# A change to a kernel

A Trainium2 kernel in raw Bass. Each change is traced through the code before it is run; then its result is given, and at the end why.

## The inputs

From the reference program:

~~~python
kernel_name = 'mk_cond_seq_d4_seqx_r4_6dd6c8'
~~~

The reference program's inputs, by name, type and shape:

~~~text
x: float32 [8, 256, 288]
cond_1152: float32 [8, 288]
L0_cond_w_adaln: float32 [288, 1728]
L0_cond_b_adaln: float32 [1728]
L0_cond_w_qkv: float32 [288, 864]
L0_cond_b_qkv: float32 [864]
L0_cond_w_proj: float32 [288, 288]
L0_cond_b_proj: float32 [288]
L0_cond_w_gate: float32 [288, 4]
L0_cond_w1: float32 [4, 288, 1152]
L0_cond_b1: float32 [4, 1152]
L0_cond_w2: float32 [4, 1152, 288]
L0_cond_b2: float32 [4, 288]
L1_cond_qkv_w: float32 [288, 864]
L1_cond_qkv_b: float32 [864]
L1_cond_proj_w: float32 [288, 288]
L1_cond_proj_b: float32 [288]
L1_cond_fc1_w: float32 [288, 1152]
L1_cond_fc1_b: float32 [1152]
L1_cond_fc2_w: float32 [1152, 288]
L1_cond_fc2_b: float32 [288]
L1_cond_ada_w: float32 [288, 1728]
L1_cond_ada_b: float32 [1728]
L2_cond_W_qkv: float32 [288, 864]
L2_cond_b_qkv: float32 [864]
L2_cond_W_proj: float32 [288, 288]
L2_cond_b_proj: float32 [288]
L2_cond_W_fc1: float32 [288, 1152]
L2_cond_b_fc1: float32 [1152]
L2_cond_W_fc2: float32 [1152, 288]
L2_cond_b_fc2: float32 [288]
L2_cond_W_ada: float32 [288, 1728]
L2_cond_b_ada: float32 [1728]
L3_cond_P: float32 [288, 64]
L3_cond_W: float32 [2016, 288]
L3_cond_b: float32 [2016]
~~~

## The kernel

This version passes the check below. Parts that the changes do not touch are left out, as marked.

~~~python
from contextlib import ExitStack
import numpy as np
import concourse.bass as bass
from concourse import mybir
F32 = mybir.dt.float32
F16 = mybir.dt.float16
ALU = mybir.AluOpType
ACT = mybir.ActivationFunctionType
AX = mybir.AxisListType
B, T, C, NH, HD, HID, NE = 8, 256, 288, 16, 18, 1152, 4
NT = B * T // 128
WS = 64.0
QS = float(HD) ** -0.5
EPS = 1e-6
D = 64
NSQ = 12
# ... lines 17 to 23 stand in the diff
    if x is None:
        return
    if isinstance(x, list):
# ... lines 27 to 30 left out
class Step(dict):
    def __init__(self, kind, sem, first, value, fields):
        super().__init__(fields)
        self.kind, self.sem, self.first, self.value, self.end = kind, sem, first, value, 0.0
    def at(self, k):
        return (self.sem, self.first + k)
# ... lines 37 to 41 left out
class Ring:
    def __init__(self, items):
        self.items, self.free = items, [[] for _ in items]
    def take(self):
        i = min((i for i, f in enumerate(self.free) if f is not None), key=lambda i: ends(self.free[i]))
        last, self.free[i] = self.free[i], None
        return i, self.items[i], last
    def held(self):
        return all(f is None for f in self.free)
class Waits:
    def __init__(self, engine):
        self.engine, self.seen = engine, {}
    def wait_ge(self, *events):
        top = {}
        for x in flat(list(events)):
            sem, value = x if isinstance(x, tuple) else (x.sem, x.value)
            if self.seen.get(id(sem), 0) < value and (id(sem) not in top or top[id(sem)][1] < value):
                top[id(sem)] = (sem, value)
        for sem, value in top.values():
            self.seen[id(sem)] = value
            self.engine.wait_ge(sem, value)
# ... lines 63 to 68 left out
        free = sorted((f for f in ring.free if f is not None), key=ends)
# ... lines 70 to 76 left out
def slot(ring):
    return slots(ring, 1)
def two(ring):
    return slots(ring, 2)
def part(g, n):
    for _ in range(n):
# ... lines 83 to 87 left out
    for _ in g:
        pass
def program(nc, I, out, scr_ada, scr_v, scr_o, scr_w1, scr_w2):
    ctx = ExitStack()
    with ctx:
        def sb(name, shape, dt=F32):
            return ctx.enter_context(nc.sbuf_tensor(name, shape, dt))
# ... lines 95 to 100 left out
        pe, dve, act, pool, sp = (Lane(n) for n in ("pe", "dve", "act", "pool", "sp"))
        newest = [0.0]
        def do(lane, kind, cost, raises=None, incs=1, **fields):
            name = raises or kind
            s = sem(name)
            st = Step(kind, s, counts[name], counts[name] + incs, fields)
            counts[name] += incs
            lane.clock = max(lane.clock, max((ends(v) for v in fields.values() if isinstance(v, (Step, list))), default=0.0) + LAT) + cost
            st.end = lane.clock + (LANDS.get(kind, 2.2) if incs >= 16 else FILL if lane is pe else 0.0)
            newest[0] = max(newest[0], st.end)
            lane.steps.append(st)
            return st
        def sooner(before, *choices):
            at = ends(before)
            return min(choices, key=lambda x: max(x[0].clock, at) + x[1])
        def mm_cost(n, cols, wide=1):
# ... lines 117 to 123 left out
        XT = sb("XT", [128, 5, NT * 128], F16)
        W1 = sb("W1", [128, 5, HID], F16)
        W2 = sb("W2", [128, 19, C], F16)
        WQ = sb("WQ", [128, 5, 3 * C], F16)
# ... lines 128 to 136 stand in the diff
        QT = [sb(f"QT{i}", [128, 8, 256], F16) for i in range(2)]
        KT = [sb(f"KT{i}", [128, 8, 256], F16) for i in range(2)]
# ... lines 139 to 144 left out
        TM = [sb(f"TM{i}", [128, C]) for i in range(2)]
        ONES = sb("ONES", [128, 128], F16)
        CT = sb("CT", [96, 3, B])
        CS = sb("CS", [96, 3, 32])
        PLUS = sb("PLUS", [96, 2])
        OSM = sb("OSM", [96, 2 * C])
        OS = [OSM[:, i * C:(i + 1) * C] for i in range(2)]
        IDF = sb("IDF", [128, 128])
        IDH = sb("IDH", [128, 128], F16)
# ... lines 154 to 159 left out
        NM = sb("NM", [128, 2, 2, 8], F16)
# ... lines 161 to 178 left out
        UT = sb("UT", [128, C])
        WU = sb("WU", [128, 5, D], F16)
        OT = sb("OT", [128, 4, 256])
# ... lines 182 to 204 left out
        YL = [over([2, C]) for _ in range(2)]
# ... lines 206 to 208 left out
        QF, KF = ([z[u][:, :, :].rearrange("p a b -> p (a b)") for u in range(2)] for z in (QT, KT))
        VF = [V32[u][:, :, :, :].rearrange("p a b c -> p (a b) c") for u in range(2)]
        Z = [STG[i][0:D, 0:256] for i in range(3)]
        MB = [STG[i][0:D, 256:256 + C] for i in range(3)]
        OUT = [STG[i][:, 544:544 + 2 * C].rearrange("p (a c) -> p a c", c=C) for i in range(3)]
        STG += [H[:, :, :, :].rearrange("p a b c -> p (a b c)")[:, 2304 * i:2304 * i + 2304].bitcast(F32) for i in range(4)]
# ... lines 215 to 221 stand in the diff
        TR = [[] for _ in range(NT)]
        consts = do(pool, "consts", 8.0, incs=1)
        xt_ones = do(dve, "xt_ones", 2.5)
        dconsts = do(dve, "dconsts", 2.0, after=consts)
        c_in = do(sp, "c_in", 0.1, incs=16)
        x_in = [do(act, "x_in", 0.1, incs=16, raises=f"x_in{q}", q=q) for q in range(4)]
        for t in range(NT):
            XW[t] = [x_in[t // 4]]
# ... lines 230 to 236 stand in the diff
                some = range(min(wide, total - k))
                yield from slots(rSTG, len(some))
                held = [rSTG.take() for _ in some]
                bufs = tuple(i for i, _, _ in held)
                ld = [do(sp, "cond_in", 0.1, raises=f"stg{i}", incs=16 + 16 * len(some) * (g == 0), bufs=bufs, g=g,
                         w=w_v[:, :, (k + g) * C:(k + g + 1) * C], bias=tuple(bias[(k + x) * C:(k + x + 1) * C] for x in some), free=free) for g, (i, _, free) in enumerate(held)]
                yield
                yield from slot(rP)
                _, j, pf = rP.take()
                m = do(pe, "cond_mm", mm_cost(3, C, 4), bufs=bufs, j=j, src=ld, silu=silu, free=pf)
                yield [m]
                o, _, of = rOS.take()
                a = do(dve, "cond_add", 0.45, bufs=bufs, j=j, o=o, plus=plus(k, len(some)), mm=m, src=ld, free=of)
                rP.free[j] = [a]
# ... lines 251 to 259 stand in the diff
            cond_done.append(stores)
        def split_cols(dst, before, w, cols, scales, bias, eager=False):
# ... lines 262 to 267 left out
            for blk in range(3):
# ... lines 269 to 271 left out
                i, ld = loads[blk]
                fin = []
                for a, b, s in scales:
                    if blk < 2:
                        x = do(act, "w_hi", 0.2 + (b - a) * 0.00085, dst=dst, blk=blk, a=a, b=b, scale=s, i=i, src=ld, free=before)
                        y = do(dve, "w_lo", 0.1 + (b - a) * 0.0011, dst=dst, blk=blk, a=a, b=b, scale=s, i=i, src=ld, hi=x, free=before)
# ... lines 278 to 287 stand in the diff
                    fin.append(do(dve, "w_zero", 0.45, dst=dst, cols=cols, free=before))
                rSTG.free[i] = fin
# ... lines 290 to 359 left out
        def hold(kind):
# ... lines 361 to 364 left out
            turns["now"] = turns["last"] = kind
        def release():
            turns["now"] = None
# ... lines 368 to 389 stand in the diff
                t = 2 * b + n
# ... lines 391 to 415 stand in the diff
            tok["v", b] = [do(sp, "tv_in", 0.1, raises=f"tv_in{u}", incs=32, u=u, b=b, src=o, free=v32_rd[u])]
            made = dict(q=[], k=[])
# ... lines 418 to 434 left out
        def maxima_tokens(b):
# ... lines 436 to 438 left out
            def maxima(first):
                for c in range(first, 4, 2):
                    yield from two(rP)
                    _, j, pf = rP.take()
                    _, j2, pf2 = rP.take()
# ... lines 444 to 460 left out
            mt_rd[0] = [t2]
            tok["qk", 1, b] = [made["q"], made["k"], t2]
# ... lines 463 to 480 stand in the diff
                tok["ind"] = [do(dve, "ind_on", 0.3, free=[*qb_rd])]
            wr_q, wr_k, wr_v, full_q, full_k = [], [], [], [], []
# ... lines 483 to 535 left out
        def maxima_rows(L, b):
# ... lines 537 to 540 left out
            def maxima(first):
                for c in range(first, 8, 2):
                    yield from two(rP)
                    _, j, pf = rP.take()
                    _, j2, pf2 = rP.take()
# ... lines 546 to 562 left out
            mt_rd[0] = [t2]
            tok["qk", L, b] = [wr_q, wr_k, t2]
# ... lines 565 to 578 stand in the diff
                rE1.free[i] = [m]
                return m
            yield from hold("exp")
            for c in range(5):
                if c < 4:
                    yield from two(rP)
                    _, j, pf = rP.take()
                    _, j2, pf2 = rP.take()
# ... lines 587 to 619 left out
        def settle_tokens(b):
# ... lines 621 to 643 left out
            rE1.free[raw] = list(outs)
            tok["o", 1, b] = outs
# ... lines 646 to 659 stand in the diff
            def exps(c, s, js, m, ef):
                tables("exp")
# ... lines 662 to 666 left out
            def av(g, s, j, jf, ready):
# ... lines 668 to 736 left out
        def finish(L, b):
# ... lines 738 to 744 stand in the diff
            ms_ = []
            for n in range(2):
# ... lines 747 to 761 left out
                rTM.free[k] = [p]
                XW[t], XR[t] = [p], []
# ... lines 764 to 771 stand in the diff
                    yield from slot(rP)
# ... lines 773 to 781 left out
        def gates(c4):
            lg = [tok["lg", t] for t in range(4 * c4, 4 * c4 + 4)]
            top = do(dve, "g_top", 0.45, incs=2, c=c4, lg=lg, free=tok.get("cw"))
# ... lines 785 to 985 left out
        def rotated(first):
# ... lines 987 to 989 left out
            for b in range(first, B, 2):
# ... lines 991 to 1016 left out
                rSTG.free[i] = [m, do(sp, "out", 0.1, raises=f"out{i}", incs=16, i=i, b=b, src=ds)]
                yield
# ... lines 1019 to 1025 stand in the diff
        class Stream:
            def __init__(self):
# ... lines 1028 to 1137 left out
        def bank(st):
            return P[st["j"]]
        def half(st):
# ... lines 1141 to 1152 stand in the diff
        def _(e):
            q = Waits(e)
            def products(o, pairs_, st):
                for k, (l, r) in enumerate(pairs_):
                    ins = e.matmul(o, l, r, start=k == 0, stop=k == len(pairs_) - 1)
# ... lines 1158 to 1163 stand in the diff
                    for g, i in enumerate(st["bufs"]):
                        ins = e.matmul(bank(st)[32 * g:32 * g + 32, 0:C], CS[:, k, :], STG[i][0:96, k * C:(k + 1) * C], start=k == 0, stop=k == 2,
                                       tile_position=(0, 32 * g))
                ins.then_inc(st.sem)
            def xb_T(st):
                (j, j2), y = st["js"], st["y"]
                q.wait_ge(consts, st["full"], st["free"])
                for n in range(2):
# ... lines 1172 to 1174 left out
                    ins = e.transpose(P[j2][0:32, 128 * n:128 * n + 128], y[:, n, 256:C], IDF[:, :])
                ins.then_inc(st.sem)
            def qkv_mm(st):
                q.wait_ge(st["x"], st["w"], st["free"])
                products(bank(st)[:, 0:C], rows_by(st["t"], WQ, st["s"] * C, (st["s"] + 1) * C), st)
            def tqk_T(st):
# ... lines 1181 to 1331 left out
            def u_T(st):
                q.wait_ge(st["src"], st["free"])
                for k in range(3):
                    src = UT[0:D, k * 128:(k + 1) * 128] if k < 2 else NP[:, :, :].rearrange("p a b -> p (a b)")
                    ins = e.transpose(bank(st)[:, k * D:(k + 1) * D], src, IDF[0:D, 0:D])
                ins.then_inc(st.sem)
            def m_mm(st):
                b = st["b"]
                sl = slice(64 * (b % 2), 64 * (b % 2) + 64)
                q.wait_ge(st["e"], st["u"], st["free"])
                e.matmul(bank(st)[0:D, 0:C], st["cur"][sl, b // 2, 1, :], UT[sl, :], start=True, stop=True).then_inc(st.sem)
            def zr_mm(st):
                b = st["b"]
                q.wait_ge(st["x"], st["u"], st["free"])
                products(bank(st)[0:D, 0:256], [(WU[:, w, :], XT[:, x, b * 256:(b + 1) * 256]) for x, w in PRODUCTS], st)
            def r_mm(st):
# ... lines 1348 to 1354 stand in the diff
                work[st.kind](st)
        @block.vector
        def _(e):
            q = Waits(e)
            def d_consts(st):
                q.wait_ge(consts)
# ... lines 1361 to 1380 left out
            def ones_rows(st):
# ... lines 1382 to 1388 left out
            def cond_add(st):
                n, plus = 32 * len(st["bufs"]), st["plus"]
                Bb = STG[st["bufs"][0]][0:n, 3 * C:4 * C]
                q.wait_ge(st["mm"], st["src"], st["free"])
                e.scalar_tensor_tensor(out=OS[st["o"]][0:n, :], in0=bank(st)[0:n, 0:C], scalar=0.0 if plus is None else PLUS[0:n, plus:plus + 1], in1=Bb,
                                       op0=ALU.add, op1=ALU.add).then_inc(st.sem)
            def w_lo(st):
                a, b, blk, v = st["a"], st["b"], st["blk"], STG[st["i"]]
                q.wait_ge(st["hi"], st["src"], st["free"])
# ... lines 1398 to 1407 stand in the diff
            def w2_lo(st):
# ... lines 1409 to 1411 left out
                q.wait_ge(st["hi"], st["src"], st["free"])
                e.scalar_tensor_tensor(out=l, in0=S, scalar=WS, in1=h, op0=ALU.mult, op1=ALU.subtract).then_inc(st.sem)
            def w2_blo(st):
                Sb = STG[st["i"]][:, 3 * C:4 * C]
                q.wait_ge(st["hi"], st["src"])
                e.scalar_tensor_tensor(out=W2[32:64, 18, :], in0=Sb[32:64, :], scalar=WS, in1=W2[32:64, 18, :], op0=ALU.mult, op1=ALU.subtract).then_inc(st.sem)
            def x_lo(st):
# ... lines 1419 to 1427 stand in the diff
                e.bn_stats(STS[st["w"]][:, st["n"], :], X[:, st["t"], :]).then_inc(st.sem)
            def ln_aggr(st):
# ... lines 1430 to 1443 stand in the diff
                z = QB[st["n"]]
                q.wait_ge(st["hi"])
                e.scalar_tensor_tensor(out=z[:, :, 18:36], in0=heads_of(st), scalar=1.0 / WS, in1=z[:, :, 0:18], op0=ALU.mult, op1=ALU.subtract).then_inc(st.sem)
            def k_lo(st):
                z = KB[st["n"]]
                q.wait_ge(st["hi"])
# ... lines 1450 to 1499 left out
            def top(st):
# ... lines 1501 to 1511 left out
            def av_norm(st):
                n = st["n"]
                q.wait_ge(st["src"], st["rec"], st["free"])
                e.tensor_tensor(YO[:, n, :].rearrange("p (h d) -> p h d", d=HD), turned_heads(st)[:, :, 0:HD],
# ... lines 1516 to 1522 stand in the diff
            def gate_views(st):
                return [LG[:, 4 * st["c"]:4 * st["c"] + 4, :], CWA[:, 4 * st["c"]:4 * st["c"] + 4, :], CWM[:, :, :]]
# ... lines 1525 to 1603 left out
                q.wait_ge(st["src"], st["at"], (st.sem, st.first) if st.first else None)
# ... lines 1605 to 1653 left out
            def u_out(st):
                ps = bank(st)
# ... lines 1656 to 1661 left out
            def wu_lo(st):
                p3 = bank(st)[:, 0:3 * D].rearrange("p (k n) -> p k n", k=3)
                q.wait_ge(st["hi"])
                e.scalar_tensor_tensor(out=WU[:, 3:5, :], in0=p3[:, 0:2, :], scalar=WS, in1=WU[:, 0:2, :], op0=ALU.mult, op1=ALU.subtract).then_inc(st.sem)
                e.scalar_tensor_tensor(out=WU[64:128, 2, :], in0=p3[64:128, 2, :], scalar=WS, in1=WU[64:128, 2, :], op0=ALU.mult, op1=ALU.subtract).then_inc(st.sem)
                q.wait_ge(st.at(2))
                e.memset(WU[96:128, 2, :], 0.0).then_inc(st.sem)
# ... lines 1669 to 1676 stand in the diff
                        v_rows=v_rows, n_low=n_low, n_first=n_first, n_copy=n_copy, p_add=p_add, p_copy=p_copy, z_out=z_out, u_out=u_out, wu_lo=wu_lo, r_add=r_add)
            for st in dve.steps:
                work[st.kind](st)
        @block.scalar
        def _(e):
            q = Waits(e)
            def xin(st):
                k = 4 * st["q"]
                e.dma_start(X[:, k:k + 4, :], x_v[:, k:k + 4, :]).then_inc(st.sem, 16)
            def silu_(st):
                q.wait_ge(st["src"], st["zero"])
                e.activation(CS[:, :, 0:B], CT[:, :, :], ACT.Silu).then_inc(st.sem)
            def w_hi(st):
                a, b = st["a"], st["b"]
                q.wait_ge(st["src"], st["free"])
                e.activation(st["dst"][:, st["blk"], a:b], STG[st["i"]][:, a:b], ACT.Copy, scale=st["scale"]).then_inc(st.sem)
            def w_hi3(st):
                a, b, z = st["a"], st["b"], st["rows"]
                q.wait_ge(st["src"], st["free"])
                e.activation(st["dst"][0:z, 2, a:b], STG[st["i"]][0:z, a:b], ACT.Copy, scale=st["scale"]).then_inc(st.sem)
            def w_bias(st):
                a, b = st["a"], st["b"]
                q.wait_ge(st["lo"])
                e.activation(st["dst"][96:97, 2, a:b], STG[st["i"]][96:97, a:b], ACT.Copy, scale=st["scale"]).then_inc(st.sem)
            def w2_hi(st):
                c = st["c"]
                q.wait_ge(st["src"], st["free"])
                e.activation(W2[:, 6 * c:6 * c + 5:2, :], STG[st["i"]][:, 0:3 * C].rearrange("p (m n) -> p m n", m=3), ACT.Copy, scale=WS).then_inc(st.sem)
# ... lines 1705 to 1716 stand in the diff
                e.activation(YL[w][:, 0, :], X[:, 2 * b, :], ACT.Identity, scale=RSS[w][:, 1, 0:1], bias=RSS[w][:, 0, 0:1])
                e.activation(YL[w][:, 1, :], X[:, 2 * b + 1, :], ACT.Identity, scale=RSS[w][:, 1, 1:2], bias=RSS[w][:, 0, 1:2]).then_inc(st.sem)
            def tv(st):
                q.wait_ge(st["src"], st["free"])
                e.activation(V1[:, st["n"], :], bank(st)[:, 0:C], ACT.Copy, scale=1.0 / WS).then_inc(st.sem)
# ... lines 1722 to 1785 left out
            def wu_hi(st):
                q.wait_ge(st["src"])
                e.activation(WU[:, 0:3, :], bank(st)[:, 0:3 * D].rearrange("p (k n) -> p k n", k=3), ACT.Copy, scale=WS).then_inc(st.sem)
            def m_out(st):
                q.wait_ge(st["src"], st["free"])
                e.activation(MB[st["i"]], bank(st)[0:D, 0:C], ACT.Copy).then_inc(st.sem)
# ... lines 1792 to 1798 stand in the diff
                work[st.kind](st)
        @block.gpsimd
        def _(e):
            q = Waits(e)
            s_fill = sem("fill")
            def consts_(st):
# ... lines 1805 to 1821 left out
            def ln_eps(st):
# ... lines 1823 to 1825 left out
                e.tensor_scalar(RSS[w][:, 0, :], MVS[w][:, :, 1], EPS, None, ALU.add).then_inc(st.sem)
            def ln_pow(st):
                w = st["w"]
                q.wait_ge(consts, st["src"])
                e.tensor_tensor(RSS[w][:, 1, :], RSS[w][:, 0, :], PH[:, :], ALU.pow).then_inc(st.sem)
            def ln_mean(st):
# ... lines 1832 to 1841 stand in the diff
                e.tensor_tensor(X[:, t, :], X[:, t, :], TM[st["k"]][:, :], ALU.add).then_inc(st.sem)
            def h_lo(st):
                m = st["m"]
                q.wait_ge(st["src"], st["free"])
                e.tensor_tensor(H[:, m, 1, :], G32[st["gi"]][:, :], H[:, m, 0, :], ALU.subtract).then_inc(st.sem)
# ... lines 1847 to 1850 left out
            def hh_root(st):
                q.wait_ge(st["src"], st["half"])
# ... lines 1853 to 1859 stand in the diff
        @block.sync
        def _(e):
            q = Waits(e)
            def cin(st):
                e.dma_start(CT[:, :, :], I["cT"].rearrange("(k p) b -> p k b", p=96)).then_inc(st.sem, 16)
            def pin(st):
                e.dma_start(AT[:, :], I["PT"]).then_inc(st.sem, 16)
            def cond_in(st):
                g, bufs = st["g"], st["bufs"]
                q.wait_ge(st["free"])
                e.dma_start(STG[bufs[g]][0:96, 0:3 * C].rearrange("p (k n) -> p k n", k=3), st["w"]).then_inc(st.sem, 16)
                if g == 0:
                    for x, bias in enumerate(st["bias"]):
# ... lines 1873 to 1879 stand in the diff
                q.wait_ge(st["free"])
                if blk < 2:
                    e.dma_start(S[:, 0:cols], w[blk * 128:(blk + 1) * 128, :]).then_inc(st.sem, 16)
                else:
                    for g in range(3):
                        e.dma_start(S[32 * g:32 * g + 32, 0:cols], w[256:288, :]).then_inc(st.sem, 16)
                    if st["bias"] is not None:
                        e.dma_start(S[96:128, 0:cols], st["bias"].partition_broadcast(32)).then_inc(st.sem, 16)
            def w2_in(st):
                i = st["i"]
                q.wait_ge(st["free"])
                e.dma_start(STG[i][:, 0:3 * C].rearrange("p (m n) -> p m n", m=3), st["w"]).then_inc(st.sem, 16)
                if st["c"] == 0:
                    e.dma_start(STG[i][:, 3 * C:4 * C], st["bias"].partition_broadcast(128)).then_inc(st.sem, 16)
            def w_keep(st):
                q.wait_ge(st["full"])
                e.dma_start(st["dst"], st["src"][:, :, :]).then_inc(st.sem, 16)
# ... lines 1897 to 1908 stand in the diff
                e.dma_start(G2[:, :, :], scr_ada[st["L"], 2 * c:2 * c + 2, 5 * C:6 * C].partition_broadcast(128)).then_inc(st.sem, 16)
            def top_row(st):
# ... lines 1911 to 1914 left out
            def wp1_in(st):
# ... lines 1916 to 1919 left out
                e.dma_start(WP1[HD:HD + 1, 0, :], st["bias"].rearrange("(a n) -> a n", a=1)).then_inc(st.sem, 16)
            def tv_out(st):
                q.wait_ge(st["src"])
                e.dma_start(scr_o[st["b"]].rearrange("(n p) c -> p n c", n=2), V1[:, :, :]).then_inc(st.sem, 16)
            def tv_in(st):
# ... lines 1925 to 1928 left out
            def t_row(st):
# ... lines 1930 to 1933 left out
            def v_in(st):
# ... lines 1935 to 1939 left out
            def u_dup(st):
                q.wait_ge(st["src"])
                e.dma_start(UT[D:2 * D, :], UT[0:D, :]).then_inc(st.sem, 16)
            def out_(st):
# ... lines 1944 to 1951 stand in the diff
                e.wait_ge(sems[name], counts[name])
# ... lines 1953 to 1955 left out
def layouts(inp):
    def r(a, *s):
        return np.ascontiguousarray(a).reshape(*s)
    I = {"x": r(inp["x"], B * T, C), "cT": np.ascontiguousarray(np.asarray(inp["cond_1152"]).T)}
# ... lines 1960 to 1963 left out
        L, n = k[:2], k[8:]
# ... lines 1965 to 1978 left out
    scr_ada = nc.dram_tensor("scr_ada", (3, B, 6 * C), F32, kind="Internal").ap()
# ... lines 1980 to 1992 left out
~~~

## The check

Each version is built for the chip and then run in the instruction-level simulator with its race detector on. The run must end, and the outputs must be finite and agree with the reference within bounds. A version can fail by a data race, a semaphore race, a deadlock, NaN or inf, wrong values, a read of memory that it has not written, or a refusal by the build. The simulator fills memory that was never written with NaN and refuses most reads of bytes that still belong to an earlier tile.

## Change 1, to the kernel above

~~~diff
--- before.py
+++ after.py
@@ -17,7 +17,7 @@
 AR = 12800
 PRODUCTS = [(0, 0), (1, 1), (2, 2), (3, 0), (4, 1), (0, 3), (1, 4)]
 LAT, FILL, TAB = 0.08, 0.15, 1.3
-LANDS = dict(w_back=6.0, w_keep=5.8, ad_in=3.9, ae_in=4.3, g2_in=4.0, x_in=7.5, w_in=5.0, w2_in=6.0, cond_in=5.0, tv_in=3.3)
+LANDS = dict(w_back=6.0, w_keep=5.8, g1_in=3.3, g2_in=4.0, x_in=7.5, w_in=5.0, w2_in=6.0, cond_in=5.0, tv_in=3.3)
 AHEAD = 3
 SLACK, BIAS = -0.3, 0.2
 def flat(x):
@@ -128,9 +128,9 @@
         WP = sb("WP", [128, 5, C], F16)
         WG = sb("WG", [128, 5, NE], F16)
         STG = [sb(f"STG{i}", [128, 1152]) for i in range(3)]
-        ADB = sb("ADB", [128, 10 * C])
-        AD1 = [ADB[:, 2 * i * C:(2 * i + 2) * C] for i in range(2)]
-        AD2 = [ADB[:, (4 + 3 * i) * C:(7 + 3 * i) * C] for i in range(2)]
+        G1 = sb("G1", [128, 2, C])
+        SC = sb("SC", [128, 3, 6, 3, B])
+        FULL = [sb(f"FULL{i}", [128, 3, 256]) for i in range(2)]
         G2 = sb("G2", [128, 2, C])
         H = sb("H", [128, 9, 2, 512], F16)
         ARENA = sb("ARENA", [128, AR], F16)
@@ -215,7 +215,7 @@
         P = [ctx.enter_context(nc.psum_tensor(f"P{i}", [128, 512], F32))[:, :] for i in range(8)]
         rP = Ring(range(8))
         rYL = [Ring([0]), Ring([1])]
-        rE, rE1, rTM, rG, rOS, rSTG = Ring([0, 1]), Ring(range(4)), Ring([0, 1]), Ring([0, 1]), Ring([0, 1]), Ring(range(7))
+        rE, rE1, rTM, rF, rG, rOS, rSTG = Ring([0, 1]), Ring(range(4)), Ring([0, 1]), Ring([0, 1]), Ring([0, 1]), Ring([0, 1]), Ring(range(7))
         XW = [[] for _ in range(NT)]
         XR = [[] for _ in range(NT)]
         TW = [[] for _ in range(NT)]
@@ -230,7 +230,7 @@
         silu = do(act, "silu", 0.5, src=c_in, zero=xt_ones)
         tok = {}
         cond_done = []
-        def cond_rows(w, bias, n, dst, plus, name, wide):
+        def cond_rows(w, bias, n, dst, plus, name, wide, L=None):
             w_v = w.rearrange("(k p) n -> p k n", p=96)
             stores, total = [], n // C
             for k in range(0, total, wide):
@@ -251,9 +251,23 @@
                 for i in bufs:
                     rSTG.free[i] = [m, a]
                 yield [a]
-                s = do(sp, "cond_out", 0.1, raises=f"os{o}", incs=16 * len(some), o=o, dst=tuple(dst[:, (k + g) * C:(k + g + 1) * C] for g in some), src=a)
-                rOS.free[o] = [s]
-                stores = [x for x in stores if x.sem is not s.sem] + [s]
+                last = []
+                some = [g for g in some if L is None or k + g in (2, 5)]
+                if some:
+                    last.append(do(sp, "cond_out", 0.1, raises=f"os{o}", incs=16 * len(some), o=o, gs=tuple(some), dst=tuple(dst[:, (k + g) * C:(k + g + 1) * C] for g in some), src=a))
+                    stores = [x for x in stores if x.sem is not last[0].sem] + last
+                if L is not None:
+                    yield from slot(rP)
+                    _, j, pf = rP.take()
+                    m = do(pe, "cond_T", 0.4, o=o, n=32 * len(bufs), j=j, src=a, free=pf)
+                    rOS.free[o] = last + [m]
+                    yield [m]
+                    c = do(act, "cond_cols", 0.65, L=L, k=k, n=len(bufs), j=j, src=m)
+                    rP.free[j] = [c]
+                    for g in range(len(bufs)):
+                        tok["cols", L, k + g] = c
+                else:
+                    rOS.free[o] = last
                 for g in some:
                     tok[name, k + g] = list(stores)
                 yield
@@ -278,10 +292,9 @@
                         fin += [x, y]
                     else:
                         x = do(act, "w_hi3", 0.2 + (b - a) * 0.00085, dst=dst, rows=96 if bias is None else 128, a=a, b=b, scale=s, i=i, src=ld, free=before)
-                        y = do(dve, "w_lo3", 0.1 + (b - a) * 0.0011, dst=dst, p=64, a=a, b=b, scale=s, i=i, src=ld, hi=x)
+                        y = do(dve, "w_lo3", 0.1 + (b - a) * 0.0011, dst=dst, rows=32 if bias is None else 64, a=a, b=b, scale=s, i=i, src=ld, hi=x)
                         fin += [x, y]
                         if bias is not None:
-                            y = do(dve, "w_lo3", 0.1 + (b - a) * 0.0011, dst=dst, p=96, a=a, b=b, scale=s, i=i, src=ld, hi=x)
                             x = do(act, "w_bias", 0.2 + (b - a) * 0.00085, dst=dst, a=a, b=b, scale=s, i=i, src=ld, lo=y)
                             fin += [x, y]
                 if blk == 2 and bias is None:
@@ -368,22 +381,22 @@
         def copy(kind, c_act, c_dve, **fields):
             lane, c = sooner([v for v in fields.values() if isinstance(v, (Step, list))], (act, c_act), (dve, c_dve))
             return do(lane, kind, c, raises=f"{kind}_{lane.name}", **fields)
-        def to_columns(b, y, full, mixed=False):
+        def to_columns(b, y, full):
             yield from two(rP)
             _, j, pf = rP.take()
             _, j2, pf2 = rP.take()
-            m = do(pe, "xb_T", 0.7, y=y, js=(j, j2), full=full, free=[pf, pf2])
+            m = do(pe, "xb_T", 0.8, y=y, js=(j, j2), full=full, free=[pf, pf2])
             yield [m]
             before = TR[2 * b] + TR[2 * b + 1]
-            hi = do(act, "x_hi", 1.0, b=b, mixed=mixed, js=(j, j2), src=m, free=before)
+            hi = do(act, "x_hi", 1.0, b=b, js=(j, j2), src=m, free=before)
             yield [hi]
-            lo = do(dve, "x_lo", 1.3, b=b, mixed=mixed, js=(j, j2), src=m, hi=hi, free=before)
+            lo = do(dve, "x_lo", 1.35, b=b, js=(j, j2), src=m, hi=hi, free=before)
             rP.free[j], rP.free[j2] = [hi, lo], [hi, lo]
             for t in (2 * b, 2 * b + 1):
                 TW[t], TR[t] = [xt_ones, hi, lo], []
             tok["read"] = [m]
             yield
-        def layernorm(w, L, b, sc, sh, rows, mixed=False, ask=None):
+        def layernorm(w, L, b, sc, sh, mixed=False):
             i, _, free = rYL[w].take()
             aggr = []
             for n in range(2):
@@ -391,25 +404,36 @@
                 s = do(dve, "ln_stats", 0.45, w=w, n=n, t=t, x=XW[t], free=tok.get(("st", w)))
                 aggr.append(do(dve, "ln_aggr", 0.18, w=w, n=n, src=s, free=tok.get(("mv", w))))
             tok["st", w] = list(aggr)
-            p = do(pool, "ln_eps", 0.6, w=w, src=aggr, free=tok.get(("mv", w)))
+            p = do(pool, "ln_eps", 0.74, w=w, src=aggr, free=tok.get(("mv", w)))
             p = do(pool, "ln_pow", 0.8, w=w, src=p)
-            p = do(pool, "ln_mean", 0.4, raises="ln_pow", w=w, src=p)
+            p = do(pool, "ln_mean", 0.35, raises="ln_pow", w=w, src=p)
             yield
             z = do(act, "ln_z", 1.2, w=w, b=b, power=p, x=[XW[2 * b], XW[2 * b + 1]], free=free)
             for t in (2 * b, 2 * b + 1):
                 XR[t] = XR[t] + [z]
             tok["mv", w] = [z]
             yield
-            while (("ada", L), 1) not in tok:
+            yield from two(rP)
+            _, j, pf = rP.take()
+            _, j2, pf2 = rP.take()
+            m = do(pe, "xb_T", 0.8, y=YL[w], js=(j, j2), full=z, free=[pf, pf2])
+            rYL[w].free[0] = [m]
+            yield [m]
+            while ("cols", L, sc) not in tok or rF.held():
                 yield "wait"
-            s = do(dve, "ln_scale", 0.76, w=w, sc=sc, src=z, rows=rows or ask())
-            yield
-            lane, cost = sooner([s], (pool, 1.5), (dve, 0.76))
-            r = do(lane, "ln_shift", cost, raises=f"ln_shift_{lane.name}", w=w, sh=sh, src=s)
-            yield
-            yield from to_columns(b, YL[w], r, mixed)
-            rYL[w].free[0] = tok["read"]
-            tok["lnd"] = [r]
+            _, i, ff = rF.take()
+            cols = [tok["cols", L, sc], tok["cols", L, sh]]
+            before = TR[2 * b] + TR[2 * b + 1]
+            hi = do(act, "m_hi", 1.1, L=L, b=b, sc=sc, sh=sh, mixed=mixed, js=(j, j2), src=m, cols=cols, free=before)
+            f = copy("full", 1.1 + BIAS, 1.15, L=L, b=b, sc=sc, sh=sh, mixed=mixed, i=i, js=(j, j2), src=m, cols=cols, free=ff)
+            rP.free[j], rP.free[j2] = [hi, f], [hi, f]
+            yield [hi, f]
+            lane, cost = sooner([hi, f], (pool, 2.3), (dve, 1.35))
+            lo = do(lane, "m_lo", cost, raises=f"m_lo_{lane.name}", b=b, i=i, src=[hi, f], free=before)
+            rF.free[i] = [lo]
+            for t in (2 * b, 2 * b + 1):
+                TW[t], TR[t] = [xt_ones, hi, lo], []
+            yield
         def prep_tokens(b, u, wr_v, full_q, full_k):
             o = do(sp, "tv_out", 0.1, incs=16, b=b, src=wr_v)
             v1_rd[0] = [o]
@@ -463,18 +487,14 @@
             yield
         qt_rd, kt_rd, v32_rd = [[], []], [[], []], [[], []]
         qb_rd, kb_rd, nm_rd, mt_rd, v1_rd = [[], []], [[], []], [[]], [[]], [[]]
-        ad_rd, ae_rd = [[], []], [[], []]
+        g1_rd = [[], []]
         flags = set()
         def prep(L, b):
             if L:
                 yield from ms.wait(L - 1, b)
             u = b % 2
-            def ask():
-                return do(sp, "ad_in", 0.1, raises=f"ad{u}", incs=16, u=u, L=L, b=b, free=ad_rd[u], src=tok[("ada", L), 1])
-            rows = ask() if (("ada", L), 1) in tok else None
-            yield
-            yield from layernorm(0, L, b, AD1[u][:, C:2 * C], AD1[u][:, 0:C], rows, L == 1, ask)
-            ad_rd[u] = list(tok["lnd"])
+            yield
+            yield from layernorm(0, L, b, 1, 0, L == 1)
             if L == 2 and b == 0:
                 tok["ind"] = [do(dve, "ind_off", 0.15, free=[*qb_rd])]
             if L == 1 and b == 0:
@@ -565,14 +585,14 @@
             yield
         ot_rd, dn_rd, yo_rd = [[]], [[]], [[]]
         def attend_tokens(b):
-            while ("qk", 1, b) not in tok or ae_rd[b % 2] is None:
+            while ("qk", 1, b) not in tok or g1_rd[b % 2] is None or (("ada", 1), 2) not in tok:
                 yield "wait"
             u = b % 2
             if b == 0:
                 for i in range(4):
                     rE1.free[i] = list(rE.free[i // 2])
-            tok["ad", b] = do(sp, "ae_in", 0.1, raises=f"ae{u}", incs=16, u=u, L=1, b=b, free=ae_rd[u], src=tok[("ada", 1), 4])
-            ae_rd[u] = None
+            tok["g1", b] = do(sp, "g1_in", 0.1, raises=f"g1_{u}", incs=16, u=u, L=1, b=b, free=g1_rd[u], src=tok[("ada", 1), 2])
+            g1_rd[u] = None
             late, sums, raw = None, None, None
             def product(c, i, ready, j, jf, js, jsf):
                 m = do(pe, "t_av", 1.05, u=u, c=c, i=i, j=j, js=js, e=ready, free=[jf, jsf], v=tok["v", b])
@@ -646,14 +666,14 @@
             ot_rd[0] = None
             yield
         def attend(L, b):
-            while ("qk", L, b) not in tok or ae_rd[b % 2] is None:
+            while ("qk", L, b) not in tok or g1_rd[b % 2] is None or (("ada", L), 2) not in tok:
                 yield "wait"
             u = b % 2
             if L == 2 and b == 0:
                 for i in range(2):
                     rE.free[i] = [rE1.free[2 * i], rE1.free[2 * i + 1]]
-            tok["ad", b] = do(sp, "ae_in", 0.1, raises=f"ae{u}", incs=16, u=u, L=L, b=b, free=ae_rd[u], src=tok[("ada", L), 4])
-            ae_rd[u] = None
+            tok["g1", b] = do(sp, "g1_in", 0.1, raises=f"g1_{u}", incs=16, u=u, L=L, b=b, free=g1_rd[u], src=tok[("ada", L), 2])
+            g1_rd[u] = None
             turned = []
             def scores(c, s, js, before):
                 return do(pe, "s_mm", 0.33, u=u, c=c, js=js, qk=tok["qk", L, b], free=before)
@@ -738,7 +758,7 @@
             while ("o", L, b) not in tok:
                 yield "wait"
             u = b % 2
-            rows = tok["ad", b]
+            rows = tok["g1", b]
             if L != 1:
                 yield from to_columns(b, YO, tok["o", L, b])
                 yo_rd[0] = tok["read"]
@@ -764,8 +784,8 @@
                 yield "free" if n == 0 else None
             if L == 1:
                 ot_rd[0] = ms_
-            yield from layernorm(1, L, b, AD2[u][:, 2 * C:3 * C], AD2[u][:, C:2 * C], rows)
-            ae_rd[u] = [tok["lnd"], v]
+            g1_rd[u] = [v]
+            yield from layernorm(1, L, b, 4, 3)
             if L == 0:
                 for n in range(2):
                     t = 2 * b + n
@@ -1019,7 +1039,7 @@
         cond_done_v = [None]
         def ada(L):
             w, b = LW[L]["a"]
-            yield from cond_rows(I[w], I[b], 6 * C, scr_ada[L], lambda k, n: 1 if k in (0, 3) else 0 if k == 4 else None, ("ada", L), 3 if L == 0 else 2)
+            yield from cond_rows(I[w], I[b], 6 * C, scr_ada[L], lambda k, n: 1 if k in (0, 3) else 0 if k == 4 else None, ("ada", L), 2, L)
         def vrows():
             yield from cond_rows(I["L3_WT"], I["L3_bp"], 11 * C, scr_v, lambda k, n: None, "v_rows", 2)
             cond_done_v[0] = cond_done[-1]
@@ -1141,12 +1161,14 @@
             return P[st["j"]].bitcast(F16)
         def columns(st):
             b, (j, j2) = st["b"], st["js"]
-            sl = slice(256 * b, 256 * b + 256)
-            if not st["mixed"]:
-                return [(slice(0, 2), P[j].rearrange("p (k t) -> p k t", k=2))], P[j2][0:32, 0:256], sl
-            return [(k, P[j][:, 256 * k:256 * k + 256].rearrange("p (e g a) -> p g e a", e=2, a=4)) for k in range(2)], P[j2][0:32, 0:256].rearrange("p (e g a) -> p g e a", e=2, a=4), sl
-        def like(st, x):
-            return x.rearrange("p (g e a) -> p g e a", e=2, a=4) if st["mixed"] else x
+            return P[j].rearrange("p (k t) -> p k t", k=2), P[j2][0:32, 0:256], slice(256 * b, 256 * b + 256)
+        def modulated(st, dst):
+            b, (j, j2) = st["b"], st["js"]
+            for k, n in enumerate((128, 128, 32)):
+                o, x = dst(k, n), P[j][:, 256 * k:256 * k + 256] if k < 2 else P[j2][0:32, 0:256]
+                if st["mixed"]:
+                    o, x = o.rearrange("p (g e a) -> p g e a", e=2, a=4), x.rearrange("p (e g a) -> p g e a", e=2, a=4)
+                yield o, x, SC[0:n, st["L"], st["sc"], k, b:b + 1], SC[0:n, st["L"], st["sh"], k, b:b + 1]
         def quads(st):
             return P[st["j"]].rearrange("p (q k n) -> p q k n", q=4, k=2)
         @block.tensor
@@ -1158,6 +1180,12 @@
                 ins.then_inc(st.sem)
             def rows_by(t, w, a, b):
                 return [(XT[:, x, t * 128:(t + 1) * 128], w[:, y, a:b]) for x, y in PRODUCTS]
+            def cond_T(st):
+                n = st["n"]
+                q.wait_ge(consts, st["src"], st["free"])
+                for k, z in enumerate((128, 128, 32)):
+                    ins = e.transpose(bank(st)[0:z, 64 * k:64 * k + n], OS[st["o"]][0:n, 128 * k:128 * k + z], IDF[0:n, 0:n])
+                ins.then_inc(st.sem)
             def cond_mm(st):
                 q.wait_ge(st["src"], st["silu"], st["free"])
                 for k in range(3):
@@ -1348,7 +1376,7 @@
                 n = st["n"]
                 q.wait_ge(st["z"], st["m"], st["free"])
                 e.matmul(bank(st)[:, 0:C], Z[st["i"]][:, n * 128:(n + 1) * 128], MB[st["i"]], start=True, stop=True).then_inc(st.sem)
-            work = dict(cond_mm=cond_mm, xb_T=xb_T, qkv_mm=qkv_mm, tqk_T=tqk_T, t_top_mm=t_top_mm, t_top_T=t_top_T, t_s=t_s, t_av=t_av, t_bc=t_bc, t_proj=t_proj, qk_T=qk_T, top_mm=top_mm, top_T=top_T, s_mm=s_mm, av=av, o_T=o_T, proj_mm=proj_mm,
+            work = dict(cond_mm=cond_mm, cond_T=cond_T, xb_T=xb_T, qkv_mm=qkv_mm, tqk_T=tqk_T, t_top_mm=t_top_mm, t_top_T=t_top_T, t_s=t_s, t_av=t_av, t_bc=t_bc, t_proj=t_proj, qk_T=qk_T, top_mm=top_mm, top_T=top_T, s_mm=s_mm, av=av, o_T=o_T, proj_mm=proj_mm,
                         gate_mm=gate_mm, up_mm=up_mm, down_mm=down_mm, pairs=pairs, hh_mm=hh_mm, v_T=v_T, v_gram=v_gram, n_T=n_T, n_sq=n_sq,
                         p_mm=p_mm, p_T=p_T, z_mm=z_mm, u_mm=u_mm, u_T=u_T, m_mm=m_mm, zr_mm=zr_mm, r_mm=r_mm)
             for st in pe.steps:
@@ -1398,10 +1426,10 @@
                 e.scalar_tensor_tensor(out=st["dst"][:, 3 + blk, a:b], in0=v[:, a:b], scalar=st["scale"], in1=st["dst"][:, blk, a:b],
                                        op0=ALU.mult, op1=ALU.subtract).then_inc(st.sem)
             def w_lo3(st):
-                a, b, p, v = st["a"], st["b"], st["p"], STG[st["i"]]
-                l = st["dst"][p:p + 32, 2, a:b]
+                a, b, z = st["a"], st["b"], 64 + st["rows"]
+                l = st["dst"][64:z, 2, a:b]
                 q.wait_ge(st["hi"], st["src"])
-                e.scalar_tensor_tensor(out=l, in0=v[p:p + 32, a:b], scalar=st["scale"], in1=l, op0=ALU.mult, op1=ALU.subtract).then_inc(st.sem)
+                e.scalar_tensor_tensor(out=l, in0=STG[st["i"]][64:z, a:b], scalar=st["scale"], in1=l, op0=ALU.mult, op1=ALU.subtract).then_inc(st.sem)
             def w_zero(st):
                 q.wait_ge(st["free"])
                 e.memset(st["dst"][96:128, 2, 0:st["cols"]], 0.0).then_inc(st.sem)
@@ -1419,9 +1447,20 @@
                 main, tail, sl = columns(st)
                 high, low, same = (XT[32 * k:32 * k + 32, 2, sl] for k in range(3))
                 q.wait_ge(st["src"], st["hi"], st["free"])
-                for k, part_ in main:
-                    e.tensor_tensor(like(st, XT[:, 3:5, :][:, k, sl]), part_, like(st, XT[:, 0:2, :][:, k, sl]), ALU.subtract)
-                e.tensor_tensor(like(st, low), tail, like(st, high), ALU.subtract)
+                e.tensor_tensor(XT[:, 3:5, sl], main, XT[:, 0:2, sl], ALU.subtract)
+                e.tensor_tensor(low, tail, high, ALU.subtract)
+                e.tensor_copy(same, high).then_inc(st.sem)
+            def full(st):
+                q.wait_ge(st["src"], st["cols"], st["free"])
+                for o, x, sc, sh in modulated(st, lambda k, n: FULL[st["i"]][0:n, k, :]):
+                    ins = e.tensor_scalar(o, x, sc, sh, ALU.mult, ALU.add)
+                ins.then_inc(st.sem)
+            def m_lo(st):
+                sl = slice(256 * st["b"], 256 * st["b"] + 256)
+                high, low, same = (XT[32 * k:32 * k + 32, 2, sl] for k in range(3))
+                q.wait_ge(st["src"], st["free"])
+                e.tensor_tensor(XT[:, 3:5, sl], FULL[st["i"]][:, 0:2, :], XT[:, 0:2, sl], ALU.subtract)
+                e.tensor_tensor(low, FULL[st["i"]][0:32, 2, :], high, ALU.subtract)
                 e.tensor_copy(same, high).then_inc(st.sem)
             def ln_stats(st):
                 q.wait_ge(st["x"], st["free"])
@@ -1430,14 +1469,6 @@
                 w, n = st["w"], st["n"]
                 q.wait_ge(st["src"], st["free"])
                 e.bn_aggr(MVS[w][:, n, :], STS[w][:, n, :]).then_inc(st.sem)
-            def ln_scale(st):
-                y = YL[st["w"]]
-                q.wait_ge(st["src"], st["rows"])
-                e.tensor_tensor(y, y, st["sc"].unsqueeze(1).broadcast_to([128, 2, C]), ALU.mult).then_inc(st.sem)
-            def ln_shift(st):
-                y = YL[st["w"]]
-                q.wait_ge(st["src"])
-                e.tensor_tensor(y, y, st["sh"].unsqueeze(1).broadcast_to([128, 2, C]), ALU.add).then_inc(st.sem)
             def heads_of(st):
                 return bank(st)[:, 0:C].rearrange("p (h d) -> p h d", d=HD)
             def q_lo(st):
@@ -1516,7 +1547,7 @@
                                 DN[:, n, :].unsqueeze(2).broadcast_to([128, NH, HD]), ALU.mult).then_inc(st.sem)
             def proj_gate(st):
                 q.wait_ge(st["src"], st["rows"], st["free"])
-                e.scalar_tensor_tensor(out=TM[st["k"]][:, :], in0=bank(st)[:, 0:C], scalar=1.0 if st["L"] == 1 else 1.0 / WS, in1=AD2[st["u"]][:, 0:C], op0=ALU.mult, op1=ALU.mult).then_inc(st.sem)
+                e.scalar_tensor_tensor(out=TM[st["k"]][:, :], in0=bank(st)[:, 0:C], scalar=1.0 if st["L"] == 1 else 1.0 / WS, in1=G1[:, st["u"], :], op0=ALU.mult, op1=ALU.mult).then_inc(st.sem)
             def logits(st):
                 q.wait_ge(st["src"])
                 e.tensor_scalar(LG[:, st["t"], :], bank(st)[:, 0:NE], 1.0 / WS, None, ALU.mult).then_inc(st.sem)
@@ -1669,8 +1700,8 @@
             def r_add(st):
                 q.wait_ge(st["src"], st["x"], st["free"])
                 e.tensor_tensor(OUT[st["i"]][:, st["n"], :], bank(st)[:, 0:C], X[:, st["t"], :], ALU.add).then_inc(st.sem)
-            work = dict(dconsts=d_consts, cond_add=cond_add, w_lo=w_lo, w_lo3=w_lo3, w_zero=w_zero, w2_lo=w2_lo, w2_blo=w2_blo, xt_ones=ones_rows, x_lo=x_lo,
-                        ln_stats=ln_stats, ln_aggr=ln_aggr, ln_scale=ln_scale, ln_shift=ln_shift, q_lo=q_lo, k_lo=k_lo, v=v, qt=qt, kt=kt, top=top,
+            work = dict(dconsts=d_consts, cond_add=cond_add, w_lo=w_lo, w_lo3=w_lo3, w_zero=w_zero, w2_lo=w2_lo, w2_blo=w2_blo, xt_ones=ones_rows, x_lo=x_lo, full=full, m_lo=m_lo,
+                        ln_stats=ln_stats, ln_aggr=ln_aggr, q_lo=q_lo, k_lo=k_lo, v=v, qt=qt, kt=kt, top=top,
                         ot=ot, av_rec=av_rec, av_norm=av_norm, ind_on=ind_on, ind_off=ind_off, tv=tv, tq=tq, tk=tk, t_top=t_top, t_out=t_out, t_rec=t_rec, t_norm=t_norm,
                         proj_gate=proj_gate, logits=logits, g_top=g_top, g_mix=g_mix,
                         h_lo=h_lo, down_gate=down_gate, skew=skew, e_copy=e_copy, e_poly=e_poly, e_sum=e_sum, e_sq=e_sq, hh_step=hh_step, hh_v=hh_v,
@@ -1705,12 +1736,28 @@
             def w2_bias(st):
                 q.wait_ge(st["src"], st["free"])
                 e.activation(W2[:, 18, :], STG[st["i"]][:, 3 * C:4 * C], ACT.Copy, scale=WS).then_inc(st.sem)
+            def cond_cols(st):
+                k, n = st["k"], st["n"]
+                ps = bank(st)[:, 0:192].rearrange("p (q s r) -> p s q r", q=3, s=2)
+                q.wait_ge(st["src"])
+                e.activation(SC[:, st["L"], k:k + n, 0:2, :], ps[:, :, 0:2, 0:B], ACT.Copy)
+                e.activation(SC[0:32, st["L"], k:k + n, 2, :], ps[0:32, :, 2, 0:B], ACT.Copy).then_inc(st.sem)
             def x_hi(st):
                 main, tail, sl = columns(st)
                 q.wait_ge(st["src"], st["free"])
-                for k, part_ in main:
-                    e.activation(like(st, XT[:, 0:2, :][:, k, sl]), part_, ACT.Copy)
-                e.activation(like(st, XT[0:32, 2, sl]), tail, ACT.Copy).then_inc(st.sem)
+                e.activation(XT[:, 0:2, sl], main, ACT.Copy)
+                e.activation(XT[0:32, 2, sl], tail, ACT.Copy).then_inc(st.sem)
+            def m_hi(st):
+                sl = slice(256 * st["b"], 256 * st["b"] + 256)
+                q.wait_ge(st["src"], st["cols"], st["free"])
+                for o, x, sc, sh in modulated(st, lambda k, n: XT[0:n, k, sl]):
+                    ins = e.activation(o, x, ACT.Identity, scale=sc, bias=sh)
+                ins.then_inc(st.sem)
+            def full(st):
+                q.wait_ge(st["src"], st["cols"], st["free"])
+                for o, x, sc, sh in modulated(st, lambda k, n: FULL[st["i"]][0:n, k, :]):
+                    ins = e.activation(o, x, ACT.Identity, scale=sc, bias=sh)
+                ins.then_inc(st.sem)
             def ln_z(st):
                 w, b = st["w"], st["b"]
                 q.wait_ge(st["power"], st["x"], st["free"])
@@ -1792,7 +1839,7 @@
             def zr_out(st):
                 q.wait_ge(st["src"], st["free"])
                 e.activation(Z[st["i"]], bank(st)[0:D, 0:256], ACT.Copy, scale=1.0 / WS).then_inc(st.sem)
-            work = dict(x_in=xin, silu=silu_, w_hi=w_hi, w_hi3=w_hi3, w_bias=w_bias, w2_hi=w2_hi, w2_bias=w2_bias, x_hi=x_hi, ln_z=ln_z,
+            work = dict(x_in=xin, silu=silu_, w_hi=w_hi, w_hi3=w_hi3, w_bias=w_bias, w2_hi=w2_hi, w2_bias=w2_bias, x_hi=x_hi, m_hi=m_hi, full=full, cond_cols=cond_cols, ln_z=ln_z,
                         tv=tv, tq=tq, tk=tk, t_top_out=t_top_out, t_out=t_out, t_exp=t_exp, q_hi=q_hi, k_hi=k_hi, v=v, qt=qt, kt=kt, ot=ot, top_out=top_out, exps=exps, g_exp=g_exp, gelu=gelu,
                         hh_row=hh_row, wu_hi=wu_hi, m_out=m_out, zr_out=zr_out)
             for st in act.steps:
@@ -1832,10 +1879,13 @@
                 w = st["w"]
                 q.wait_ge(st["src"])
                 e.tensor_tensor(RSS[w][:, 0, :], NMS[w][:, :], RSS[w][:, 1, :], ALU.mult).then_inc(st.sem)
-            def ln_shift(st):
-                y = YL[st["w"]]
-                q.wait_ge(st["src"])
-                e.tensor_tensor(y, y, st["sh"].unsqueeze(1).broadcast_to([128, 2, C]), ALU.add).then_inc(st.sem)
+            def m_lo(st):
+                sl = slice(256 * st["b"], 256 * st["b"] + 256)
+                high, low, same = (XT[32 * k:32 * k + 32, 2, sl] for k in range(3))
+                q.wait_ge(st["src"], st["free"])
+                e.tensor_tensor(XT[:, 3:5, sl], FULL[st["i"]][:, 0:2, :], XT[:, 0:2, sl], ALU.subtract)
+                e.tensor_tensor(low, FULL[st["i"]][0:32, 2, :], high, ALU.subtract)
+                e.tensor_copy(same, high).then_inc(st.sem)
             def x_add(st):
                 t = st["t"]
                 q.wait_ge(st["src"], st["x"], st["free"])
@@ -1853,7 +1903,7 @@
                 e.tensor_tensor(N2[:, 1:2], N2[:, 0:1], HP[:, :], ALU.pow).then_inc(st.sem)
             def ut0(st):
                 e.memset(UT[0:D, :], 0.0).then_inc(st.sem)
-            work = dict(consts=consts_, ln_eps=ln_eps, ln_pow=ln_pow, ln_mean=ln_mean, ln_shift=ln_shift, x_add=x_add,
+            work = dict(consts=consts_, ln_eps=ln_eps, ln_pow=ln_pow, ln_mean=ln_mean, m_lo=m_lo, x_add=x_add,
                         h_lo=h_lo, ex0=ex0, hp=hp, hh_root=hh_root, ut0=ut0)
             for st in pool.steps:
                 work[st.kind](st)
@@ -1873,7 +1923,7 @@
                         e.dma_start(STG[bufs[0]][32 * x:32 * x + 32, 3 * C:4 * C], bias.partition_broadcast(32)).then_inc(st.sem, 16)
             def cond_out(st):
                 q.wait_ge(st["src"])
-                for g, dst in enumerate(st["dst"]):
+                for g, dst in zip(st["gs"], st["dst"]):
                     e.dma_start(dst, OS[st["o"]][32 * g:32 * g + B, :]).then_inc(st.sem, 16)
             def w_in(st):
                 S, w, blk, cols = STG[st["i"]], st["w"], st["blk"], st["cols"]
@@ -1897,12 +1947,9 @@
             def w_back(st):
                 q.wait_ge(st["free"], st["saved"])
                 e.dma_start(st["dst"][:, :, :], st["src"]).then_inc(st.sem, 16)
-            def ad_in(st):
+            def g1_in(st):
                 q.wait_ge(st["free"], st["src"])
-                e.dma_start(AD1[st["u"]], scr_ada[st["L"], st["b"], 0:2 * C].partition_broadcast(128)).then_inc(st.sem, 16)
-            def ae_in(st):
-                q.wait_ge(st["free"], st["src"])
-                e.dma_start(AD2[st["u"]], scr_ada[st["L"], st["b"], 2 * C:5 * C].partition_broadcast(128)).then_inc(st.sem, 16)
+                e.dma_start(G1[:, st["u"], :], scr_ada[st["L"], st["b"], 2 * C:3 * C].partition_broadcast(128)).then_inc(st.sem, 16)
             def g2_in(st):
                 c = st["c"]
                 q.wait_ge(st["free"], st["src"])
@@ -1944,8 +1991,8 @@
                 b = st["b"]
                 q.wait_ge(st["src"])
                 e.dma_start(out_v[:, 2 * b:2 * b + 2, :], OUT[st["i"]]).then_inc(st.sem, 16)
-            work = dict(c_in=cin, p_in=pin, cond_in=cond_in, cond_out=cond_out, w_in=w_in, w2_in=w2_in, w_keep=w_keep, w_back=w_back, ad_in=ad_in,
-                        ae_in=ae_in, g2_in=g2_in, top_row=top_row, wp1_in=wp1_in, tv_out=tv_out, tv_in=tv_in, t_row=t_row, v_in=v_in, u_dup=u_dup, out=out_)
+            work = dict(c_in=cin, p_in=pin, cond_in=cond_in, cond_out=cond_out, w_in=w_in, w2_in=w2_in, w_keep=w_keep, w_back=w_back, g1_in=g1_in,
+                        g2_in=g2_in, top_row=top_row, wp1_in=wp1_in, tv_out=tv_out, tv_in=tv_in, t_row=t_row, v_in=v_in, u_dup=u_dup, out=out_)
             for st in sp.steps:
                 work[st.kind](st)
             for name in ("out0", "out1", "out2", "os0", "os1", "tv_out", "w1_keep", "w2_keep"):
~~~

### Trace

1. Hunks in order.
 - `LANDS`: only cost estimates change.
 - `ADB`, `AD1`, `AD2` go; `G1`, `SC`, `FULL` come; ring `rF` has two slots.
 - `cond_rows` gains `L`, stores only chunks 2 and 5, and adds `cond_T` (PE, one bank) and `cond_cols` (ACT into `SC`).
 - `w_lo3`: with a bias, two 32-row instructions become one of 64 rows.
 - `to_columns` loses `mixed`.
 - `layernorm` drops `ln_scale`/`ln_shift`, transposes raw z, then runs `m_hi`, `full`, `m_lo`.
 - `ad_in`/`ae_in` are replaced by `g1_in` (semaphores `g1_0`, `g1_1`).
 - `ada(0)` goes from width 3 to 2.
 - The engine bodies and `work` tables follow.

2. Space. Removed per partition: 10·288·4 = 11520 B. Added: `G1` 2304, `SC` 3·6·3·8·4 = 1728, `FULL` 2·3·256·4 = 6144, in all 10176 B. The total shrinks.

3. `ada(0)` at width 2. Trips are k = 0, 2, 4 with two buffers each. `plus` gives column 1 at k=0, none at k=2, column 0 at k=4. Scale chunk 1 sits in rows 32:64 at k=0, and chunk 4 in rows 0:32 at k=4. The unchanged lambda already served the other layers at width 2, and its `k == 4` case exists only for that width. The lines filling `PLUS` are left out.

4. Stores. At k=0 the filter `k + g in (2, 5)` leaves nothing, so no DMA is made and `last` is empty. At k=2, `gs=(0,)`, chunk 2; at k=4, `gs=(1,)`, chunk 5. `incs=16 * len(some)` is 16, and `zip(st["gs"], st["dst"])` issues one DMA of 16, reading `OS[32 * g:32 * g + B]` with the true g. Counts agree. Can an `os{o}` semaphore have two DMAs in flight? The next `cond_add` on that slot waits for `of`, which is `last + [m]`, so an earlier store has landed. With L None, `some` is whole and `rOS.free[o] = last` is the old behaviour.

5. `cond_T`. n = 64. Inputs are `OS[0:64, 128k:128k+z]`, z = 128, 128, 32; outputs are `bank[0:z, 64k:64k+64]`, 192 fp32 columns of one bank. All 64 rows were written by `cond_add` over `[0:n]`. The slot `j` comes from `rP` with `free=pf` waited, and `IDF` is covered by `consts`, which `xb_T` also waits on. These transposes overwrite, so no accumulation is at stake.

6. `cond_cols`. Column index = 64q + 32s + r. `ps[:, :, 0:2, 0:B]` is [128, 2, 2, 8], against `SC[:, L, k:k+2, 0:2, :]` of the same shape; the tail is [32, 2, 8] on both sides. Chunk k+s lands at index k+s. Rows 32:128 of tail index 2 are never written; `modulated` reads `SC[0:n, ...]` with n = 32 there. Each (L, chunk) is written once, so no WAR wait is needed. `tok["cols", L, ...]` is set for all six chunks.

7. Readers of the modulation. `prep` uses sc=1, sh=0, both from k=0. `finish` uses sc=4, sh=3; the loop tests only chunk 4, but chunk 3 comes from the earlier k=2 trip, so its key exists. Both `m_hi` and `full` wait on `st["cols"]`.

8. Mixed order. `xb_T` puts the tail at `P[j2][0:32, 128n...]`, and `columns` reads `P[j]` as k·256 + t; `modulated` uses the same offsets. With `mixed`, input is `(e g a)` and output `(g e a)`, both [p, 32, 2, 4], as the removed code had. `FULL` takes the same output order, so `m_lo` subtracts like from like.

9. Fold of `w_lo3`. With bias, z = 64 + 64 = 128; without, z = 96. `w_hi3` has written rows 0:128 or 0:96 first, and staging rows 96:128 hold the bias. `w_bias` waits on `lo`, now the wide instruction that covers row 96. Same bytes in the same order.

10. `m_lo` on Pool. Operands are SBUF: `FULL`, `XT`. It never touches PSUM, so the GpSimd ban is respected. Do the three instructions depend on one another across Q7 cores? The second and third read `FULL[0:32]` and `XT[0:32, 2]`, written by ACT or DVE and waited through `src=[hi, f]`; neither reads an output of the previous Pool instruction. Outputs at partitions 32 and 64 from inputs at 0: the Trainium skill does not say whether Pool may shift partitions; DVE's `x_lo` does it. `xt_ones` against this write: ACT passed `silu`, which waits for it, and `m_lo` follows `m_hi`.

11. XT reuse. `before = TR[2b] + TR[2b+1]` is read after the waiting loop, so it holds the latest readers; `m_hi` and `m_lo` both wait on it. `FULL` reuse waits on `rF.free` = `[lo]`.

12. Same-bank reads. `m_hi` (ACT) and `full`, often on DVE, both depend on `src=m` and read banks j and j2; nothing orders one after the other, whereas `x_lo` waits for `hi`. By the Trainium skill (PSUM), ScalarE and VectorE reading one bank and quadrant together collide on silicon, reads included. Does the check report this? Both are reads and no byte is changed; bank release waits on `[hi, f]`, so the next PE write is ordered. A detector of unordered conflicting accesses has no write here, but a bank-level one would trip. This stays open.

13. G1. `g1_in` waits on `tok[("ada", L), 2]`, set at k=2, and on `g1_rd[u]`; `attend` loops until both exist. `proj_gate` reads `G1[:, st["u"], :]` after `rows`. `g1_rd[u] = [v]` follows the loop over n; its lines are partly left out. Chunk 5 still reaches `scr_ada` for `g2_in`.

14. Holding banks. `layernorm` now keeps two banks while yielding "wait" for `cols`; `cond_rows` needs one at a time out of eight. The stream scheduler is left out, but two or four held banks leave room.

15. Weighing. Data paths, counts, shapes and lifetimes close. The riskiest new access is the unordered ACT and DVE read of banks j and j2; what bounds it is `rP.free[j], rP.free[j2] = [hi, f], [hi, f]`, with no writer between. The forecast is a pass, with a bank conflict as the likeliest failure.

Verdict before the run: it passes the check (chance of passing: 62 in 100).

### Result

The version failed with a data race.

~~~text
PsumBankConflict: PSUM bank conflict (core 0): DVE READ(P4) and the earlier Activation READ(P4) both use PSUM bank 4, partitions 0-31, and nothing orders them: the earlier instruction is Activation instruction #20 and engine DVE is only synchronized with Activation instructions through #17.
Prior Instruction I-17032 : ACT Activation wait:S[s_cond_cols]>=1 out=[dt.float16@XT_set:[[10240, 128], [1, 256]]] in=[dt.float32@P4_set:[[512, 128], [1, 256]], dt.float32@SC_set:[[432, 128], [1, 1]], dt.float32@SC_set+24:[[432, 128], [1, 1]], 0] func=ActivationFunctionType.Identity 
Current Instruction I-12425 : DVE TensorScalarPtr wait:S[s_cond_cols]>=1 out=[dt.float32@FULL0_set:[[768, 128], [1, 256]]] in=[dt.float32@P4_set:[[512, 128], [1, 256]], dt.float32@SC_set+24:[[432, 128], [1, 1]], dt.float32@SC_set:[[432, 128], [1, 1]]] op0=AluOpType.mult reverse0=False op1=AluOpType.add reverse1=False apply_transpose=False is_tensor_scalar_addr=False is_scalar_tensor_tensor=False is_tensor_tensor_scan=False negate_second_output=False 
~~~

## Trying a fix

Step 12 found it: Activation instruction #20 is `m_hi` reading P4, DVE's TensorScalarPtr is `full`, and DVE is synchronized only through #17. A repair must order `full` after `hi`; adding `hi` to its `src` keeps either lane available. No other printed new bank has two readers.

~~~diff
--- before.py
+++ after.py
@@ -426,5 +426,5 @@
             before = TR[2 * b] + TR[2 * b + 1]
             hi = do(act, "m_hi", 1.1, L=L, b=b, sc=sc, sh=sh, mixed=mixed, js=(j, j2), src=m, cols=cols, free=before)
-            f = copy("full", 1.1 + BIAS, 1.15, L=L, b=b, sc=sc, sh=sh, mixed=mixed, i=i, js=(j, j2), src=m, cols=cols, free=ff)
+            f = copy("full", 1.1 + BIAS, 1.15, L=L, b=b, sc=sc, sh=sh, mixed=mixed, i=i, js=(j, j2), src=[m, hi], cols=cols, free=ff)
             rP.free[j], rP.free[j2] = [hi, f], [hi, f]
             yield [hi, f]
~~~

Both `full` bodies already wait on `st["src"]`, so DVE now reads banks j and j2 only after the last `m_hi` read. On ACT the wait is for an earlier step of the same queue, so no cycle arises. No count or space changes. The planner may pick lanes differently, and a later fault, such as one in `m_lo` on Pool, may have been hidden; the rest of the trace makes a pass likely. Chance of passing: 83 in 100.

The patched version failed with a data race.

~~~text
RaceCondition: Serialization hazard (Pool instruction with Q7 core 2 writing SBUF partitions 32-47 then Pool instruction with Q7 core 0 writing SBUF partitions 32-47): the earlier instruction is Pool instruction #28 and engine Pool is only synchronized with Pool instructions through #27 when the current instruction issues; two Q7 cores both reading, or both writing, the same 16 SBUF partitions at the same time can corrupt data and hang the Pool engine (seen on trn2 hardware). Make the Pool engine wait for the earlier instruction's completion before it issues the current one.
Earlier instruction:
I-20057 :  PL TensorTensor wait:S[s_full_act]>=1 out=[dt.float16@XT_set+6400:[[10240, 128], [2048, 2], [1, 256]]] in=[dt.float32@FULL1_set:[[768, 128], [1, 512]], dt.float16@XT_set+256:[[10240, 128], [2048, 2], [1, 256]]] op=AluOpType.subtract 
Current instruction:
[cut]
~~~

### A second try, on top of the first

The PSUM conflict no longer shows; a fault it hid does. Pool instruction #28, I-20057, is the first subtract of `m_lo`. It writes `XT[:, 3:5, sl]` on 128 partitions, so core 2 writes 32-47. The current instruction is cut, but core 0 writing 32-47 fits the next subtract into `low`, which starts at partition 32. Pool is synchronized only through #27. Step 10 checked data dependence, not shared partitions. Core 0 of the copy into `same`, at 64, meets core 4 likewise, and a following full-height Pool step meets both tail writes. The Pool `m_lo` of the change set this off. A repair must wait after the first subtract and after the copy; three counted increments keep Pool in use.

~~~diff
--- before.py
+++ after.py
@@ -430,5 +430,5 @@
             yield [hi, f]
             lane, cost = sooner([hi, f], (pool, 2.3), (dve, 1.35))
-            lo = do(lane, "m_lo", cost, raises=f"m_lo_{lane.name}", b=b, i=i, src=[hi, f], free=before)
+            lo = do(lane, "m_lo", cost, raises=f"m_lo_{lane.name}", incs=3 if lane is pool else 1, b=b, i=i, src=[hi, f], free=before)
             rF.free[i] = [lo]
             for t in (2 * b, 2 * b + 1):
@@ -1884,7 +1884,9 @@
                 high, low, same = (XT[32 * k:32 * k + 32, 2, sl] for k in range(3))
                 q.wait_ge(st["src"], st["free"])
-                e.tensor_tensor(XT[:, 3:5, sl], FULL[st["i"]][:, 0:2, :], XT[:, 0:2, sl], ALU.subtract)
-                e.tensor_tensor(low, FULL[st["i"]][0:32, 2, :], high, ALU.subtract)
+                e.tensor_tensor(XT[:, 3:5, sl], FULL[st["i"]][:, 0:2, :], XT[:, 0:2, sl], ALU.subtract).then_inc(st.sem)
+                q.wait_ge(st.at(1))
+                e.tensor_tensor(low, FULL[st["i"]][0:32, 2, :], high, ALU.subtract).then_inc(st.sem)
                 e.tensor_copy(same, high).then_inc(st.sem)
+                q.wait_ge(st)
             def x_add(st):
                 t = st["t"]
~~~

The first wait completes the 128-partition subtract before core 0 writes at 32 or 64; the last completes both tail writes before any later Pool step. Pool raises three increments and the planner counts three, while DVE keeps one, so readers wait for the right total. Both waits are on instructions already issued, so neither can block forever. Left-out Pool steps just before `m_lo`, or another hidden fault, remain the risk; a pass is likelier. Chance of passing: 82 in 100.

The patched version passed the check.

The run confirms both repairs together, though the patched version was not run on a chip. The patch cures both faults and keeps the change, giving up the overlap of `m_hi` with a `full` on DVE; a `full` on ACT now waits for `m_hi` too, which the bank rule does not ask. No run tested the two Pool waits apart, and the message shows only a collision that the first of them prevents; the need for the closing one follows from the rule. The closing `q.wait_ge(st)` holds Pool even where the next step could not collide, and the increment on `low` is counted but not waited for by itself. The word "must" in both tries is too strict: the bank rule would also be met with `m_hi` ordered after `full` or with both on ACT, and the Pool rule with `m_lo` kept on DVE.

## Why change 1 failed

Two rules decide the case. The Trainium skill's PSUM page lets no two engines use one bank and quadrant at once, reads against reads included. Before the change ACT's `x_hi` and DVE's `x_lo` read the banks, and `x_lo` waited for `hi`.

The second rule is about Pool. Its Q7 cores are counted from the start partition of the operand, so an instruction that starts at another partition gives the same partitions to other cores. Consecutive Pool instructions do not hold the cores back against each other, as the skill's GPSIMD page says, so two such writes, or two such reads, of the same 16 partitions need a completion wait even where no data passes between them. Before the change the tail writes at partitions 32 and 64 ran on DVE, in `x_lo`; Pool's `ln_shift` was one instruction over 128 partitions.

On hardware overlapping bank reads would do harm: the PSUM page reports error status 1004 and colliding readers mostly returning wrong data. The hazard of two cores on the same 16 partitions is real on trn2 as well.

The trace in hindsight. Step 12 found the exact pair and the skill's rule, then left it open with "A detector of unordered conflicting accesses has no write here". The rule counts reads, so the rule and not that doubt should have settled the forecast. Step 15 then took `rP.free[j], rP.free[j2] = [hi, f], [hi, f]` as a bound; that line orders the next user of the bank, not the two readers.

Step 10 asked whether one Pool instruction reads an output of the one before. It had the start partitions in view, "Outputs at partitions 32 and 64 from inputs at 0", but did not count the cores that write them. The first subtract writes all 128 partitions of `XT[:, 3:5, sl]`, so cores 2 and 3 hold 32-63 and cores 4 and 5 hold 64-95, while both tail writes use cores 0 and 1. That the bytes differ, columns 3 and 4 against column 2, does not help.

Step 7's "both from k=0" and the totals of step 2 hold.

To carry over. When a change lets two engines use one PSUM bank and quadrant, if only to read, look for something that orders the two uses against each other; a shared producer and a joint release of the bank do not. When work moves to Pool, count the cores from each operand's start partition: where different cores of two instructions both write, or both read, the same 16 partitions, the later one needs a wait even when they share no bytes. Different starts alone do not ask for one: the patch that passed has no wait between the tail writes at 32 and 64.
